# A change to a kernel

A Trainium2 kernel in Tile for eight cores. Each change is traced through the code before it is run; then its result is given, and at the end why.

## The inputs

From the reference program:

~~~python
kernel_name = 'mk_conv_preact_d4_conv_nchw64_d0df46'
~~~

The reference program's inputs, by name, type and shape, before any split over the cores:

~~~text
x: bfloat16 [4, 64, 256, 256]
L0_conv_w_in: bfloat16 [384, 64]
L0_conv_w_dw: bfloat16 [384, 1, 3, 3]
L0_conv_fft_filter: bfloat16 [384, 1, 1, 8, 5]
L0_conv_w_out: bfloat16 [64, 192]
L1_conv_kernel: bfloat16 [64, 64, 3, 3]
L2_conv_core: bfloat16 [64, 64, 1, 1]
L2_conv_periphery: bfloat16 [8]
L2_conv_threshold: bfloat16 [1]
L2_conv_scale: bfloat16 [1]
L3_conv_weights1: bfloat16 [64, 64, 16, 16, 2]
L3_conv_weights2: bfloat16 [64, 64, 16, 16, 2]
~~~

## The kernel

This version passes the check below. Parts that the changes do not touch are left out, as marked.

~~~python
import numpy as np
import ml_dtypes
import concourse.bass as bass
import concourse.tile as tile
from concourse import mybir
from concourse.kernels.custom_comms.mesh import tile_mesh_allgather_device, tile_mesh_alltoall_device
F32 = mybir.dt.float32
BF16 = mybir.dt.bfloat16
AF = mybir.ActivationFunctionType
OP = mybir.AluOpType
from concourse.libnrt import PhysicalAddress, get_dma_mask_from_physical, logical_to_physical_core_id
GROUPS = [list(range(8))]
# ... lines 13 to 18 left out
def _consts():
    bf = ml_dtypes.bfloat16
    c = {}
    ky, kx = np.meshgrid(np.arange(8), np.arange(5), indexing="ij")
    wk = np.where((kx == 0) | (kx == 4), 1.0, 2.0) / 64.0
    er, ec = np.meshgrid(np.arange(8), np.arange(8), indexing="ij")
    kb = np.zeros((40, 9, 64), np.float32)
# ... lines 26 to 32 left out
    perm = np.zeros((64, 64, 64), np.float32)
    for r in range(8):
        for cc in range(8):
# ... lines 36 to 59 left out
    ew = np.concatenate([np.cos(ang), -np.sin(ang)], 1)
# ... lines 61 to 63 left out
        for par in range(2):
# ... lines 65 to 70 left out
    eh = np.zeros((128, 2, 2, 32), np.float32)
    for hh in range(2):
        sl = slice(64 * hh, 64 * hh + 64)
# ... lines 74 to 78 left out
    ih = np.zeros((64, 128), np.float32)
# ... lines 80 to 82 left out
    jm = np.zeros((128, 128), np.float32)
# ... lines 84 to 88 left out
    ei = np.concatenate([f[:, None] * np.cos(ang.T), -f[:, None] * np.sin(ang.T)], 0)
# ... lines 90 to 96 left out
def to_rank(tc, cc, r, dst, src, sem, acquire):
    for arm in tc.SwitchCoreId([mybir.EngineType.Pool], n=128):
        me = arm.logical % 8
        if me != r:
            pa, mask = send_route(arm, r)
            cc.remote_dma(dst(me), src, remote_sem=sem, pid=pa.pnc, routing_id=pa.rid, dma_engine_mask=mask)
        else:
            total = 0
            for s in range(8):
                if s != r:
                    lg = arm.logical - me + s
                    ph = logical_to_physical_core_id(lg, arm.node_id_4)
                    total += bin(get_dma_mask_from_physical(ph, int(arm) % 128)).count("1")
            cc.wait_entry_barrier(synchronizes=acquire)
            cc.wait_inc(sem, total, acquire=acquire)
def kernel(tc, ins, outs):
# ... lines 113 to 116 left out
    hf = pid % 2
    pair = pid // 2
    is0 = pid == 0
    mm = nc.tensor.matmul
    V, S, G = nc.vector, nc.scalar, nc.gpsimd
    cst = {n: nc.inline_tensor(a, name="cst_" + n) for n, a in _consts().items()}
    gd = nc.dram_tensor("gspill", [192, 128, 306], BF16)
    from contextlib import ExitStack
    main = ExitStack()
    const = main.enter_context(tc.tile_pool(name="const", bufs=1))
    small = main.enter_context(tc.tile_pool(name="small", bufs=1))
    def ct(n, shape, dt):
        t = const.tile(shape, dt, name="c_" + n)
        nc.scalar.dma_start(out=t[:], in_=cst[n][:, :])
        return t
    identb = ct("identb", [128, 128], BF16)
# ... lines 133 to 136 left out
    V.tensor_copy(out=keep[:], in_=misc[:, bass.ds(hf * 3, 3)])
    def stats_exchange(idx, mv, psum_pool, nrep):
        st = small.tile([128, 2], F32, name=f"st{idx}")
        V.tensor_copy(out=st[:, 0:1], in_=mv[:, 0:1])
        V.scalar_tensor_tensor(out=st[:, 1:2], in0=mv[:, 0:1], scalar=mv[:, 0:1], in1=mv[:, 1:2], op0=OP.mult, op1=OP.add)
        ps = psum_pool.tile([2, 32], F32, name=f"stps{idx}", tag="stps")
        mm(ps[:], lhsT=st[:], rhs=grp[:], start=True, stop=True)
        mine = small.tile([2, 32], F32, name=f"mine{idx}")
        V.tensor_scalar_mul(out=mine[:], in0=ps[:], scalar1=1.0 / 8.0)
# ... lines 146 to 148 left out
    def group_scale(idx, every, psum_pool, eps=1e-5):
        sm = small.tile([2, 32], F32, name=f"sm{idx}")
# ... lines 151 to 161 left out
        ps = psum_pool.tile([128, 2], F32, name=f"exps{idx}", tag="stps")
        mm(ps[:], lhsT=ex[:].rearrange("p a b c -> p (a b c)"), rhs=identf[0:2, 0:2], start=True, stop=True)
        ms = small.tile([128, 2], F32, name=f"ms{idx}")
        V.tensor_copy(out=ms[:], in_=ps[:])
        return mean_rstd(idx, ms[:, 0:1], ms[:, 1:2], eps)
    def mean_rstd(idx, mean, ex2, eps):
        n = mean.shape[-1]
        var = small.tile([128, n], F32, name=f"var{idx}")
        V.tensor_tensor(out=var[:], in0=mean, in1=mean, op=OP.mult)
        V.tensor_tensor(out=var[:], in0=ex2, in1=var[:], op=OP.subtract)
        V.tensor_scalar(out=var[:], in0=var[:], scalar1=0.0, scalar2=eps, op0=OP.max, op1=OP.add)
        rstd = small.tile([128, n], F32, name=f"rstd{idx}")
        S.activation(out=rstd[:], in_=var[:], func=AF.Sqrt)
        V.reciprocal(out=rstd[:], in_=rstd[:])
# ... lines 176 to 188 stand in the diff
            for h in range(2):
                eng = nc.sync
                eng.dma_start(
                    out=xr[h * 64 : h * 64 + 64, r0 : r0 + 16, :],
                    in_=x[0, :, bass.ds(hf * 128 + (h * 64 + r0), 16), :],
# ... lines 194 to 200 left out
        V.bn_aggr(out=mv0[:], in_=bst[:].rearrange("p a b -> p (a b)"))
        every0 = stats_exchange("0", mv0, pps, 1)
        win = pp.tile([128, 3, 2, 64], BF16, name="win")
        wv = ins["L0_conv_w_in"][:, :].rearrange("(k p) c -> p k c", p=128)
# ... lines 205 to 216 left out
        kb = pp.tile([40, 9, 64], F32, name="kb")
# ... lines 218 to 245 left out
        V.tensor_tensor(out=uc[:, :, 1, :], in0=pt[:, :, 0, :], in1=pt[:, :, 1, :], op=OP.add)
        G.tensor_tensor(out=uc[:, :, 4, :], in0=pt[:, :, 1, :], in1=pt[:, :, 2, :], op=OP.add)
        V.tensor_tensor(out=uc[:, :, 0, :], in0=uc[:, :, 1, :], in1=pt[:, :, 2, :], op=OP.add)
        S.copy(out=uc[:, :, 2, :], in_=pt[:, :, 0, :])
        S.copy(out=uc[:, :, 3, :], in_=pt[:, :, 2, :])
        ua = pp.tile([64, 5, 384], F32, name="ua")
        V.tensor_tensor(out=ua[:], in0=uc[:, 0, :, :], in1=uc[:, 1, :, :], op=OP.add)
        G.tensor_tensor(out=ub[:, 4, :, :], in0=uc[:, 1, :, :], in1=uc[:, 2, :, :], op=OP.add)
        V.tensor_tensor(out=ub[:, 0, :, :], in0=ua[:], in1=uc[:, 2, :, :], op=OP.add)
# ... lines 255 to 260 stand in the diff
        nb = small.tile([128, 2], F32, name="nb0")
        V.tensor_scalar(out=nb[:, 0:1], in0=mean0, scalar1=rstd0[:], scalar2=-1.0, op0=OP.mult, op1=OP.mult)
        V.tensor_scalar(out=nb[:, 1:2], in0=mean0, scalar1=rk[:], scalar2=-1.0, op0=OP.mult, op1=OP.mult)
        for i in range(9):
            sc, bi = (rstd0, nb[:, 0:1]) if i < 8 else (rk, nb[:, 1:2])
            dst = xn[:, i, :, :].rearrange("p t (b r c) -> p (t b) r c", b=2, r=8)
            src = xr[:, 8 * i : 8 * i + 8, :].rearrange("p r (q c) -> p q r c", c=8)
            if i % 2:
# ... lines 269 to 375 stand in the diff
    kT = x1p.tile([128, 9, 64], F32, name="kT")
    with (
        tc.tile_pool(name="g2", bufs=2) as g2p,
# ... lines 379 to 407 stand in the diff
                    i0 = 8 * (u0 + 2 * q) + r
                    V.bn_stats(
# ... lines 410 to 415 stand in the diff
            nc.scalar.dma_start(
                out=kern[:, d, :, :], in_=ins["L1_conv_kernel"][:, :, :, :].rearrange("o i a b -> o i (a b)")
            )
        for t in range(9):
            ps = pps.tile([128, 64], F32, name="ktps", tag="ktps")
# ... lines 421 to 426 left out
        V.bn_aggr(out=mv1[:], in_=bst1[:].rearrange("p a b -> p (a b)"))
        every1 = stats_exchange("1", mv1, pps, 1)
        mean1, rstd1 = group_scale("1", every1, pps)
        for h in range(2):
            sl = slice(64 * h, 64 * h + 64)
            V.tensor_scalar_mul(out=w1[sl, :, sl], in0=kT[sl, :, :], scalar1=rstd1[sl, :])
        mhl1 = small.tile([128, 2], BF16, name="mhl1")
        V.tensor_copy(out=mhl1[:, 0:1], in_=mean1)
        V.tensor_tensor(out=mhl1[:, 1:2], in0=mean1, in1=mhl1[:, 0:1], op=OP.subtract)
# ... lines 436 to 440 left out
        V.tensor_copy(out=bt1[:], in_=bps[:])
        V.tensor_scalar(out=bias1[:], in0=bt1[:, 0:1], scalar1=bt1[:, 1:2], scalar2=-1.0, op0=OP.add, op1=OP.mult)
        V.tensor_tensor(out=w1[:, 4, :], in0=w1[:, 4, :], in1=identb[:], op=OP.add)
        def pads(idx, t, mean, colL, colR, top, bot):
            V.tensor_scalar(out=t[:, :, colL], in0=t[:, :, colL], scalar1=0.0, scalar2=mean, op0=OP.mult, op1=OP.add)
            V.tensor_scalar(out=t[:, :, colR], in0=t[:, :, colR], scalar1=0.0, scalar2=mean, op0=OP.mult, op1=OP.add)
            for m, rows in ((1, top), (2, bot)):
                mk = small.tile([128, 1], F32, name=f"mk{idx}{m}")
                V.tensor_scalar(out=mk[:], in0=keep[:, m : m + 1], scalar1=-1.0, scalar2=1.0, op0=OP.mult, op1=OP.add)
                V.tensor_tensor(out=mk[:], in0=mk[:], in1=mean, op=OP.mult)
                V.tensor_scalar(
                    out=t[:, rows, :], in0=t[:, rows, :], scalar1=keep[:, m : m + 1], scalar2=mk[:],
                    op0=OP.mult, op1=OP.add,
                )
        pads("1", x1, mean1, 14, 271, slice(5, 7), slice(71, 73))
    l2 = ExitStack()
    x2p = l2.enter_context(tc.tile_pool(name="x2p", bufs=1, side="right"))
    x2 = x2p.tile([128, 66, 258], BF16, name="x2")
# ... lines 459 to 464 stand in the diff
            ps = cps.tile([128, 2, 256], F32, name="c1", tag="c1")
            for t in range(9):
                dy, dx = t // 3 - 1, t % 3 - 1
                mm(
                    ps[:], lhsT=w1[:, t, :], rhs=x1[:, i + dy : i + dy + 2, 15 + dx : 271 + dx],
# ... lines 470 to 481 stand in the diff
    nc.scalar.dma_start(out=blk[:], in_=cst["blk"][:, :])
    prm = small.tile([128, 10], BF16, name="prm")
    for k, (n, m) in enumerate((("L2_conv_periphery", 8), ("L2_conv_threshold", 1), ("L2_conv_scale", 1))):
        lo = [0, 8, 9][k]
        nc.scalar.dma_start(out=prm[:, lo : lo + m], in_=ins[n][:].partition_broadcast(128))
    prf = small.tile([128, 10], F32, name="prf")
    V.tensor_copy(out=prf[:], in_=prm[:])
    thr = small.tile([128, 1], F32, name="thr")
# ... lines 490 to 509 stand in the diff
            nc.scalar.dma_start(out=core[:, d, :], in_=ins["L2_conv_core"][:, :, 0, 0])
        cT = x2p.tile([128, 64], F32, name="cT")
        ps = pps.tile([128, 64], F32, name="ctps", tag="ctps")
        mm(ps[:], lhsT=core[:].rearrange("o d i -> o (d i)"), rhs=identb[0:64, 0:64], start=True, stop=True)
        V.tensor_copy(out=cT[:], in_=ps[:])
        mv2 = small.tile([128, 2], F32, name="mv2")
        V.bn_aggr(out=mv2[:], in_=bst2[:].rearrange("p a b -> p (a b)"))
# ... lines 517 to 519 left out
        V.tensor_scalar_mul(out=cR[:], in0=cT[:], scalar1=rstd2[:])
        kk = [0, 1, 2, 3, None, 4, 5, 6, 7]
        for h in range(2):
            sl = slice(64 * h, 64 * h + 64)
# ... lines 524 to 528 left out
        V.tensor_copy(out=mhl2[:, 0:1], in_=mean2)
        V.tensor_tensor(out=mhl2[:, 1:2], in0=mean2, in1=mhl2[:, 0:1], op=OP.subtract)
# ... lines 531 to 535 left out
        V.tensor_copy(out=bt2[:], in_=bps[:])
        bias2 = small.tile([128, 2], F32, name="bias2")
        for j in range(2):
            V.tensor_scalar(
                out=bias2[:, j : j + 1], in0=bt2[:, j, 0:1], scalar1=bt2[:, j, 1:2], scalar2=-1.0,
                op0=OP.add, op1=OP.mult,
# ... lines 542 to 558 stand in the diff
            V.tensor_tensor(out=dif[:, 1, :, :], in0=xb, in1=xa, op=OP.subtract)
            V.tensor_tensor(out=dif[:, 2, :, 0:257], in0=xb[:, :, 1:258], in1=xa[:, :, 0:257], op=OP.subtract)
# ... lines 561 to 581 stand in the diff
                    mm(
                        pb[:], lhsT=w2[:, t, :], rhs=x2[:, i + dy : i + dy + 2, 1 + dx : 257 + dx],
                        start=(t == 0), stop=(t == 8),
# ... lines 585 to 590 left out
                V.scalar_tensor_tensor(
                    out=sel[:], in0=dv[:].rearrange("p a b -> p (a b)"), scalar=thr[:], in1=dl[:],
                    op0=OP.is_gt, op1=OP.mult,
                )
                ro = rb * RB + 2 * q
                V.scalar_tensor_tensor(
                    out=x3[:, ro : ro + 2, :].rearrange("p a b -> p (a b)"), in0=pa[:].rearrange("p a b -> p (a b)"),
# ... lines 598 to 645 stand in the diff
        for g in range(4):
            rps = rtps.tile([128, 4, 128], F32, name="rps", tag="rps")
            for k in range(4):
                for ri in range(2):
                    mm(
# ... lines 651 to 670 left out
    with tc.tile_pool(name="mixps", bufs=1, space=bass.MemoryType.PSUM) as mps:
        sm3 = small.tile([2, 4, 32], F32, name="sm3")
        ev4 = every3[:].rearrange("p (b h) f -> p b h f", h=2)
        V.tensor_tensor(out=sm3[:], in0=ev4[:, :, 0, :], in1=ev4[:, :, 1, :], op=OP.add)
# ... lines 675 to 685 left out
        V.tensor_copy(out=ms3[:], in_=eps3[:])
# ... lines 687 to 690 left out
        V.tensor_copy(out=dct[:, 0:1], in_=misc[:, 8:9])
        V.tensor_copy(out=dcm[:], in_=dct[:, bass.ds(pid, 1)])
        dcs = small.tile([128, 4], F32, name="dcs")
        V.tensor_scalar_mul(out=dcs[:], in0=mean3, scalar1=dcm[:])
        rv = recv[:].rearrange("p (b h) m -> p b h m", h=2)
        cmb = p3.tile([128, 4, 64], F32, name="cmb")
        V.tensor_tensor(out=cmb[:, :, 0:32], in0=rv[:, :, 0, 0:32], in1=rv[:, :, 1, 0:32], op=OP.add)
        V.tensor_tensor(out=cmb[:, :, 32:64], in0=rv[:, :, 0, 32:64], in1=rv[:, :, 1, 32:64], op=OP.subtract)
        V.tensor_tensor(out=cmb[:, :, 0], in0=cmb[:, :, 0], in1=dcs[:], op=OP.subtract)
# ... lines 700 to 706 left out
        V.tensor_copy(out=s2v[:, :, 0, :], in_=opv)
        V.tensor_copy(out=s2v[:, :, 1, 0:32], in_=opv[:, :, 0:32])
        V.tensor_scalar_mul(out=s2v[:, :, 1, 32:64], in0=opv[:, :, 32:64], scalar1=-1.0)
# ... lines 710 to 713 left out
    with tc.tile_pool(name="itps", bufs=2, space=bass.MemoryType.PSUM) as itps:
# ... lines 715 to 727 left out
        for g in range(16):
# ... lines 729 to 734 left out
            evac3(
                zt[:, :, :, g * 4 : g * 4 + 4].rearrange("p r h o -> p h r o"),
                ps[:].rearrange("p o (h r) -> p h r o", h=2),
            ) if False else None
            for h in range(2):
# ... lines 740 to 751 stand in the diff
            for q in range(RC // 2):
                ps = yps.tile([128, 512], F32, name="yp", tag="yp")
                for j in range(2):
                    r = rc * RC + 2 * q + j
                    mm(
# ... lines 757 to 759 left out
                r = rc * RC + 2 * q
                V.scalar_tensor_tensor(
# ... lines 762 to 777 stand in the diff
~~~

## The check

Each version is built for the chip and then run in the instruction-level simulator with its race detector on. The run must end, and the outputs must be finite and agree with the reference within bounds. A version can fail by a data race, a semaphore race, a deadlock, NaN or inf, wrong values, a read of memory that it has not written, or a refusal by the build. The simulator fills memory that was never written with NaN and refuses most reads of bytes that still belong to an earlier tile. Tile gives a tile its slot at its first write; tiles of one tag take their slots in the order in which the code first writes them, while other ready work may be reordered; a deadlock over slots is found when the kernel is built.

## Change 1, to the kernel above

~~~diff
--- before.py
+++ after.py
@@ -176,13 +176,110 @@
         return mean, rstd
     woutT = const.tile([96, 2, 64], BF16, name="woutT")
     l0 = ExitStack()
-    l0p = l0.enter_context(tc.tile_pool(name="l0", bufs=1))
+    l0r = ExitStack()
+    l0p = l0r.enter_context(tc.tile_pool(name="l0", bufs=1, side="right"))
     xn = l0p.tile([128, 9, 16, 128], BF16, name="xn")
     perm = l0p.tile([64, 64, 64], BF16, name="perm")
     nc.scalar.dma_start(out=perm[:], in_=cst["perm"][:, :].rearrange("p (a b) -> p a b", a=64))
     ub = l0p.tile([64, 5, 5, 384], BF16, name="ub")
     winT = l0p.tile([128, 384], BF16, name="winT")
-    with tc.tile_pool(name="prep", bufs=1) as pp, tc.tile_pool(name="prepps", bufs=2, space=bass.MemoryType.PSUM) as pps:
+    banks = l0.enter_context(tc.tile_pool(name="banks", bufs=8, space=bass.MemoryType.PSUM))
+    def bank(name):
+        return banks.tile([128, 512], F32, name=name, tag="bk")
+    class pps:
+        @staticmethod
+        def tile(shape, dt, name, tag):
+            return bank(name)[0 : shape[0], 0 : shape[1]]
+    NP = 16
+    NCLS = 2
+    ROT = [0, 64, 32, 96]
+    HP = NP // NCLS
+    wpool = l0.enter_context(tc.tile_pool(name="wts", bufs=1))
+    wts = []
+    for i in range(2):
+        wt = wpool.tile([128, 2 * NP, 256], BF16, name=f"wt{i}")
+        G.memset(wt[:], 0.0)
+        wts.append(wt)
+    def ctype(c, b):
+        lo, hi = 8 * b, 8 * b + 7
+        s = tuple(d for d in (-1, 0, 1) if lo <= c + d <= hi)
+        return {(-1, 0, 1): 0, (-1, 0): 1, (-1,): 2, (1,): 3, (0, 1): 4, (): None}[s]
+    def opos(r, c, cls):
+        if r >= 7:
+            n = (r - 7) * 16 + c - 1
+        elif c >= 15:
+            n = 32 + (r - 1) * 2 + c - 15
+        else:
+            n = 44 + (r - 1) * 14 + c - 1
+        return (n + ROT[cls]) % 128
+    def runs(r, c0, c1, cls):
+        out_ = []
+        for c in range(c0, c1 + 1):
+            p = opos(r, c, cls)
+            if out_ and out_[-1][1] + out_[-1][2] == p:
+                out_[-1][2] += 1
+            else:
+                out_.append([c, p, 1])
+        return out_
+    ev = [0]
+    ev_order = ["SV"]
+    def evac(out, in_):
+        e = ev_order[0][ev[0] % len(ev_order[0])]
+        ev[0] += 1
+        if e == "S":
+            S.copy(out=out, in_=in_)
+        else:
+            (V if e == "V" else G).tensor_copy(out=out, in_=in_)
+    def gen_chunk(ch):
+        p0 = ch * NP
+        wt = wts[ch % 2]
+        wv = wt[:].rearrange("p (s o) k -> p s o k", s=2)
+        def newps():
+            return bank("wps")[:].rearrange("p (c s o) -> p c s o", s=2, o=NP)
+        def gen(ps, pcol, r, c, a, b, qb):
+            mm(
+                ps[qb * 64 : qb * 64 + 64, pcol, :, :],
+                lhsT=perm[:, (r % 8) * 8 + c % 8, :],
+                rhs=ub[:, ctype(r, a), ctype(c, b), :].rearrange("p (s o) -> p s o", s=2)[:, :, p0 : p0 + NP],
+                start=True, stop=True,
+            )
+        for kt, rows in ((0, range(1, 9)), (1, range(7, 9))):
+            for r in rows:
+                ps = newps()
+                for c in range(1, 17):
+                    for b in range(2):
+                        if ctype(c, b) is not None:
+                            gen(ps, c - 1, r, c, kt, b, b)
+                for b, c0, c1 in ((0, 1, 8), (1, 7, 16)):
+                    sl = slice(64 * b, 64 * b + 64)
+                    if kt:
+                        q = 128 + (r - 7) * 16
+                        evac(
+                            wv[sl, :, :, q + c0 - 1 : q + c1],
+                            ps[sl, c0 - 1 : c1, :, :].rearrange("p c s o -> p s o c"),
+                        )
+                        continue
+                    for cls in range(NCLS):
+                        os_ = slice(cls * HP, cls * HP + HP)
+                        for c, p, n in runs(r, c0, c1, cls):
+                            evac(
+                                wv[sl, :, os_, p : p + n],
+                                ps[sl, c - 1 : c - 1 + n, :, os_].rearrange("p c s o -> p s o c"),
+                            )
+        ps = newps()
+        for j, r in enumerate(range(1, 9)):
+            for c in (15, 16):
+                gen(ps, j * 2 + c - 15, r, c, 0, 2, 0)
+        evac(wv[0:64, :, :, 224:236], ps[0:64, 0:12, :, :].rearrange("p c s o -> p s o c"))
+        ps2 = newps()
+        for j, r in enumerate(range(7, 9)):
+            for c in (15, 16):
+                gen(ps2, j * 2 + c - 15, r, c, 1, 2, 0)
+        for j in range(2):
+            q = j * 16 + 14
+            evac(wv[0:64, :, :, 160 + q : 162 + q], ps[0:64, 12 + 2 * j : 14 + 2 * j, :, :].rearrange("p c s o -> p s o c"))
+            evac(wv[0:64, :, :, 192 + q : 194 + q], ps2[0:64, 2 * j : 2 * j + 2, :, :].rearrange("p c s o -> p s o c"))
+    with tc.tile_pool(name="prep", bufs=1) as pp:
         xr = pp.tile([128, 72, 256], BF16, name="xr")
         for q in range(4):
             r0 = q * 16
@@ -255,6 +352,7 @@
         S.copy(out=ub[:, 1, :, :], in_=ua[:])
         S.copy(out=ub[:, 2, :, :], in_=uc[:, 0, :, :])
         S.copy(out=ub[:, 3, :, :], in_=uc[:, 2, :, :])
+        gen_chunk(0)
         mean0, rstd0 = group_scale("0", every0, pps)
         rk = small.tile([128, 1], F32, name="rk")
         V.tensor_tensor(out=rk[:], in0=rstd0[:], in1=keep[:, 0:1], op=OP.mult)
@@ -269,107 +367,135 @@
                 S.activation(out=dst, in_=src, func=AF.Identity, scale=sc[:], bias=bi)
             else:
                 V.tensor_scalar(out=dst, in0=src, scalar1=sc[:], scalar2=bi, op0=OP.mult, op1=OP.add)
-    def ctype(c, b):
-        lo, hi = 8 * b, 8 * b + 7
-        s = tuple(d for d in (-1, 0, 1) if lo <= c + d <= hi)
-        return {(-1, 0, 1): 0, (-1, 0): 1, (-1,): 2, (1,): 3, (0, 1): 4, (): None}[s]
-    NP = 16
     with (
-        tc.tile_pool(name="wts", bufs=1) as wpool,
-        tc.tile_pool(name="yb", bufs=2) as ypool,
+        tc.tile_pool(name="yb", bufs=1) as ypool,
         tc.tile_pool(name="gb", bufs=2) as gpool,
-        tc.tile_pool(name="evps", bufs=2, space=bass.MemoryType.PSUM) as evps,
-        tc.tile_pool(name="fps", bufs=2, space=bass.MemoryType.PSUM) as fps,
     ):
-        wts = []
         ybs = []
-        for i in range(2):
-            wt = wpool.tile([128, 2 * NP, 4, 128], BF16, name=f"wt{i}")
-            (V if i == 0 else G).memset(wt[:], 0.0)
-            wts.append(wt)
-            yb = wpool.tile([128, 2 * NP, 19, 18], BF16, name=f"yb{i}")
+        for i in range(3):
+            yb = ypool.tile([128, 2 * NP, 19, 18], BF16, name=f"yb{i}")
             G.memset(yb[:, :, :, 0], 0.0)
             G.memset(yb[:, :, :, 17], 0.0)
             G.memset(yb[:, :, 18, :], 0.0)
             ybs.append(yb)
-        ev = [0]
-        def evac(out, in_):
-            ev[0] += 1
-            if ev[0] % 2:
-                S.copy(out=out, in_=in_)
-            else:
-                V.tensor_copy(out=out, in_=in_)
-        for ch in range(192 // NP):
+        def win_chunks(ch):
             p0 = ch * NP
-            wt, yb = wts[ch % 2], ybs[ch % 2]
             wrhs = [
-                winT[h * 64 : h * 64 + 64, :].rearrange("p (s o) -> p s o", s=2)[:, :, p0 : p0 + NP] for h in range(2)
+                winT[h * 64 : h * 64 + 64, :].rearrange("p (s o) -> p s o", s=2)[:, :, p0 : p0 + 2 * NP]
+                for h in range(2)
             ]
             for i in range(9):
-                pss = [evps.tile([128, 16, 2, NP], F32, name=f"yps{h}", tag=f"ev{h}") for h in range(2)]
-                for t in range(16):
+                for th in range(2):
+                    pss = [bank(f"yps{h}")[:].rearrange("p (t s o) -> p t s o", t=8, s=2) for h in range(2)]
+                    for t in range(8):
+                        for h in range(2):
+                            lhs = xn[h * 64 : h * 64 + 64, i, th * 8 + t, :]
+                            mm(pss[h][:, t, :, :], lhsT=lhs, rhs=wrhs[h], start=True, stop=True)
                     for h in range(2):
-                        lhs = xn[h * 64 : h * 64 + 64, i, t, :]
-                        mm(pss[h][:, t, :, :], lhsT=lhs, rhs=wrhs[h], start=True, stop=True)
-                for h in range(2):
-                    u = (1 + i if i < 8 else 0) if h == 0 else (9 + i if i < 8 else 17)
-                    evac(yb[:, :, u, 1:17], pss[h][:].rearrange("p t s o -> p (s o) t"))
-            def gen(ps, pcol, r, c, a, b, qb):
-                rt = ctype(r, a)
-                cc = ctype(c, b)
+                        u = (1 + i if i < 8 else 0) if h == 0 else (9 + i if i < 8 else 17)
+                        for d in range(2):
+                            yv = ybs[(ch + d) % 3][:].rearrange("p (s o) a b -> p s o a b", s=2)
+                            evac(
+                                yv[:, :, :, u, 1 + 8 * th : 9 + 8 * th],
+                                pss[h][:, :, :, d * NP : d * NP + NP].rearrange("p t s o -> p s o t"),
+                            )
+        def fused_chunk(ch):
+            p0 = ch * NP
+            wt, yb = wts[ch % 2], ybs[ch % 3]
+            gt = gpool.tile([128, NP, 306], BF16, name="gt")
+            own = (slice(0, 18), slice(0, 17))
+            below = (slice(1, 19), slice(0, 17))
+            nxt = (slice(0, 18), slice(1, 18))
+            nxtb = (slice(1, 19), slice(1, 18))
+            queues = [[] for _ in range(4)]
+            sets = []
+            for st_ in range(NP // 2):
+                c2, j = st_ % (NCLS // 2), st_ // (NCLS // 2)
+                sets.append([(2 * c2 + d, (2 * c2 + d) * HP + j) for d in range(2)])
+                for s in range(2):
+                    for d, (cls, o) in enumerate(sets[-1]):
+                        g0 = ROT[cls] // 32
+                        for g in range(4):
+                            todo = [(g * 32, own)]
+                            if g == g0:
+                                todo += [(128, below), (160, nxt), (192, nxtb)]
+                            elif g == (g0 + 1) % 4:
+                                todo += [(224, nxt)]
+                            for n, (w0, win) in enumerate(todo):
+                                queues[g].append((st_, s, d, s * NP + o, w0, win, n == 0, n == len(todo) - 1))
+            left = {}
+            for q in queues:
+                for t in q:
+                    left[t[0:3]] = left.get(t[0:3], 0) + 1
+            ges = {}
+            heads, clock, live = [0] * 4, [0] * 4, {}
+            cur = 0
+            while cur < len(sets):
+                best = None
+                for g in range(4):
+                    if heads[g] < len(queues[g]) and queues[g][heads[g]][0] <= cur + 1:
+                        if best is None or clock[g] < clock[best]:
+                            best = g
+                st_, s, d, o, w0, win, first, last = queues[best][heads[best]]
+                heads[best] += 1
+                clock[best] += 1
+                if (st_, s, d) not in live:
+                    live[st_, s, d] = bank(f"f{s}{d}")[:, 0:306].rearrange("p (a b) -> p a b", a=18)
+                ps = live[st_, s, d]
                 mm(
-                    ps[qb * 64 : qb * 64 + 64, pcol, :, :],
-                    lhsT=perm[:, (r % 8) * 8 + c % 8, :],
-                    rhs=ub[:, rt, cc, :].rearrange("p (s o) -> p s o", s=2)[:, :, p0 : p0 + NP],
-                    start=True, stop=True,
-                )
-            for kt, rows in ((0, range(1, 9)), (1, range(7, 9))):
-                for r in rows:
-                    ps = evps.tile([128, 16, 2, NP], F32, name="wps", tag=f"ev{r % 2}")
-                    for c in range(1, 17):
-                        for b in range(2):
-                            if ctype(c, b) is not None:
-                                gen(ps, c - 1, r, c, kt, b, b)
-                    pc = (r - 1) * 16
-                    evac(wt[0:64, :, kt, pc : pc + 8], ps[0:64, 0:8, :, :].rearrange("p c s o -> p (s o) c"))
-                    evac(wt[64:128, :, kt, pc + 6 : pc + 16], ps[64:128, 6:16, :, :].rearrange("p c s o -> p (s o) c"))
-            for kt, a, rows in ((2, 0, range(1, 9)), (3, 1, range(7, 9))):
-                nr = len(rows)
-                ps = evps.tile([128, 16, 2, NP], F32, name="wps", tag=f"ev{kt % 2}")
-                for j, r in enumerate(rows):
-                    for c in (15, 16):
-                        gen(ps, j * 2 + c - 15, r, c, a, 2, 0)
-                for cc in range(2):
-                    r0 = rows[0] - 1
-                    evac(
-                        wt[0:64, :, kt, :].rearrange("p o (r c) -> p o r c", c=16)[:, :, r0 : r0 + nr, 14 + cc],
-                        ps[0:64, 0 : 2 * nr, :, :].rearrange("p (r c) s o -> p c (s o) r", c=2)[:, cc, :, :],
+                    ps[best * 32 : best * 32 + 32], lhsT=wt[:, o, w0 : w0 + 32], rhs=yb[:, o, win[0], win[1]],
+                    start=first, stop=last, tile_position=(0, best * 32),
+                )
+                left[st_, s, d] -= 1
+                if s == 0 and left[st_, 0, d] == 0:
+                    ges[st_, d] = gpool.tile([128, 306], BF16, name="ge", tag="ge", bufs=4)
+                    S.activation(out=ges[st_, d][:], in_=live[st_, 0, d].rearrange("p a b -> p (a b)"), func=AF.Gelu)
+                if left[st_, 0, d] == 0 and left[st_, 1, d] == 0:
+                    V.tensor_tensor(
+                        out=gt[:, sets[st_][d][1], :], in0=live[st_, 1, d].rearrange("p a b -> p (a b)"),
+                        in1=ges[st_, d][:], op=OP.mult,
                     )
-            gt = gpool.tile([128, NP, 306], BF16, name="gt")
-            for j in range(NP):
-                pso = []
-                for s in range(2):
-                    o = s * NP + j
-                    ps = fps.tile([128, 18, 17], F32, name=f"f{s}", tag=f"f{s}")
-                    mm(ps[:], lhsT=wt[:, o, 0, :], rhs=yb[:, o, 0:18, 0:17], start=True, stop=False)
-                    mm(ps[:], lhsT=wt[:, o, 1, :], rhs=yb[:, o, 1:19, 0:17], start=False, stop=False)
-                    mm(ps[:], lhsT=wt[:, o, 2, :], rhs=yb[:, o, 0:18, 1:18], start=False, stop=False)
-                    mm(ps[:], lhsT=wt[:, o, 3, :], rhs=yb[:, o, 1:19, 1:18], start=False, stop=True)
-                    pso.append(ps)
-                ge = gpool.tile([128, 306], BF16, name="ge", tag="ge", bufs=3)
-                S.activation(out=ge[:], in_=pso[0][:].rearrange("p a b -> p (a b)"), func=AF.Gelu)
-                V.tensor_tensor(out=gt[:, j, :], in0=pso[1][:].rearrange("p a b -> p (a b)"), in1=ge[:], op=OP.mult)
-            nc.sync.dma_start(out=gd[p0 : p0 + NP, :, :].rearrange("o p n -> p o n"), in_=gt[:])
+                while cur < len(sets) and not any(left[cur, s_, d_] for s_ in range(2) for d_ in range(2)):
+                    cur += 1
+            for cls in range(NCLS):
+                q0 = ROT[cls]
+                for lo, hi in ((q0, 128), (0, q0)):
+                    if lo < hi:
+                        nc.sync.dma_start(
+                            out=gd[p0 + cls * HP : p0 + cls * HP + HP, (lo - q0) % 128 : (lo - q0) % 128 + hi - lo, :].rearrange("o p n -> p o n"),
+                            in_=gt[lo:hi, cls * HP : cls * HP + HP, :],
+                        )
+        def reload(pool, k, r):
+            g2 = pool.tile([96, 16, 306], BF16, name=f"g2{k}", tag=f"g2{k}")
+            for c, p, n in runs(r + 1, 1, 16, 0):
+                nc.sync.dma_start(out=g2[:, c - 1 : c - 1 + n, :], in_=gd[k * 96 : k * 96 + 96, p : p + n, :])
+            return g2
+        g2st = ExitStack()
+        NCK = 192 // NP
+        ev_order[0] = "SV"
+        win_chunks(0)
+        for ch in range(NCK):
+            if ch + 1 < NCK:
+                gen_chunk(ch + 1)
+            if ch + 2 == NCK:
+                l0r.close()
+                g2a = g2st.enter_context(tc.tile_pool(name="g2a", bufs=2, side="right"))
+                xres = g2a.tile([128, 80, 272], BF16, name="xres", bufs=1)
+                G.memset(xres[:, :, 0:15], 0.0)
+                G.memset(xres[:, :, 271:272], 0.0)
+                nc.scalar.dma_start(out=xres[0:64, 7:80, 15:271], in_=x[0, :, bass.ds(hf * 128, 73), :])
+                nc.scalar.dma_start(out=xres[64:128, 0:71, 15:271], in_=x[0, :, bass.ds(hf * 128 + 57, 71), :])
+                nc.scalar.dma_start(out=xres[0:64, 0:7, 15:271], in_=x[0, :, bass.ds(hf * 121, 7), :])
+                nc.scalar.dma_start(out=xres[64:128, 71:80, 15:271], in_=x[0, :, bass.ds(hf * 119 + 128, 9), :])
+                pre = [reload(g2a, 0, r) for r in range(2)]
+            fused_chunk(ch)
+            if ch % 2 == 0 and ch + 2 < NCK:
+                win_chunks(ch + 2)
     l0.close()
+    wmp = main.enter_context(tc.tile_pool(name="wmp", bufs=1))
     x12 = ExitStack()
     x1p = x12.enter_context(tc.tile_pool(name="x1p", bufs=1))
     x1 = x1p.tile([128, 80, 272], BF16, name="x1")
-    G.memset(x1[:, :, 0:15], 0.0)
-    G.memset(x1[:, :, 271:272], 0.0)
-    nc.scalar.dma_start(out=x1[0:64, 7:80, 15:271], in_=x[0, :, bass.ds(hf * 128, 73), :])
-    nc.scalar.dma_start(out=x1[64:128, 0:71, 15:271], in_=x[0, :, bass.ds(hf * 128 + 57, 71), :])
-    nc.scalar.dma_start(out=x1[0:64, 0:7, 15:271], in_=x[0, :, bass.ds(hf * 121, 7), :])
-    nc.scalar.dma_start(out=x1[64:128, 71:80, 15:271], in_=x[0, :, bass.ds(hf * 119 + 128, 9), :])
     bst1 = small.tile([128, 32, 6], F32, name="bst1")
     w1 = x1p.tile([128, 9, 128], BF16, name="w1")
     G.memset(w1[:], 0.0)
@@ -379,29 +505,27 @@
         tc.tile_pool(name="wops", bufs=2, space=bass.MemoryType.PSUM) as wops,
     ):
         x1v = x1[:].rearrange("p (u r) (t c) -> p u r t c", r=8, c=16)
+        xrv = xres[:].rearrange("p (u r) (t c) -> p u r t c", r=8, c=16)
         for r in range(8):
-            gk = []
-            for k in range(2):
-                g2 = g2p.tile([96, 16, 306], BF16, name=f"g2{k}", tag=f"g2{k}")
-                nc.sync.dma_start(out=g2[:], in_=gd[k * 96 : k * 96 + 96, r * 16 : r * 16 + 16, :])
-                gk.append(g2)
+            gk = [pre[r] if r < 2 else reload(g2a, 0, r), reload(g2p, 1, r)]
             for cg in range(4):
                 ps = wops.tile([128, 4, 512], F32, name="wo_ps", tag="wo_ps")
                 for j in range(4):
                     c = cg * 4 + j
-                    for h in range(2):
-                        for k in range(2):
+                    for k in range(3):
+                        for h in range(2):
                             mm(
                                 ps[h * 64 : h * 64 + 64, j, 0:170],
-                                lhsT=woutT[:, k, :],
-                                rhs=gk[k][:, c, h * 136 : h * 136 + 170],
-                                start=(k == 0), stop=(k == 1),
+                                lhsT=woutT[:, k, :] if k < 2 else identb[:, h * 64 : h * 64 + 64],
+                                rhs=gk[k][:, c, h * 136 : h * 136 + 170] if k < 2 else xrv[:, :, r, :, c],
+                                start=(k == 0), stop=(k == 2),
                             )
-                for j in range(4):
-                    dst = x1v[:, :, r, :, cg * 4 + j]
-                    V.tensor_tensor(
-                        out=dst, in0=ps[:, j, 0:170].rearrange("p (u t) -> p u t", t=17), in1=dst, op=OP.add
-                    )
+                dst = x1v[:, :, r, :, cg * 4 : cg * 4 + 4]
+                src = ps[:, :, 0:170].rearrange("p j (u t) -> p u t j", t=17)
+                if cg == 3:
+                    V.tensor_copy(out=dst, in_=src)
+                else:
+                    S.copy(out=dst, in_=src)
             u0 = 0 if r == 7 else 1
             for q in range(4):
                 for e in range(1):
@@ -410,6 +534,7 @@
                         out=bst1[:, r * 4 + q, :],
                         in_=x1[:].rearrange("p (u r) c -> p u r c", r=8)[:, u0 + 2 * q : u0 + 2 * q + 2, r, 15:271],
                     )
+    g2st.close()
     with tc.tile_pool(name="p1ps", bufs=2, space=bass.MemoryType.PSUM) as pps:
         kern = x1p.tile([64, 2, 64, 9], BF16, name="kern")
         for d in range(2):
@@ -459,6 +584,23 @@
     V.memset(x2[:, :, 0:1], 0.0)
     V.memset(x2[:, :, 257:258], 0.0)
     bst2 = small.tile([128, 32, 6], F32, name="bst2")
+    wrst = ExitStack()
+    wrp = wrst.enter_context(tc.tile_pool(name="wrp", bufs=1, side="right"))
+    wm = wmp.tile([128, 64, 128], BF16, name="wm")
+    if True:
+        for tb in range(2):
+            wr = wrp.tile([128, 64, 2, 16, 2], BF16, name=f"wr{tb}")
+            src = ins[f"L3_conv_weights{tb + 1}"]
+            for d in range(2):
+                nc.sync.dma_start(out=wr[d * 64 : d * 64 + 64], in_=src[:, :, :, :, :])
+            wmv = wm[:].rearrange("p (par tb kx) o -> p par tb kx o", par=2, tb=2)
+            for par in range(2):
+                def wsl(sl, ri):
+                    return wr[sl, :, par, :, ri].rearrange("p o k -> p k o")
+                G.tensor_copy(out=wmv[0:64, par, tb, :, 0:64], in_=wsl(slice(0, 64), 0))
+                G.tensor_copy(out=wmv[0:64, par, tb, :, 64:128], in_=wsl(slice(0, 64), 1))
+                G.tensor_scalar_mul(out=wmv[64:128, par, tb, :, 0:64], in0=wsl(slice(64, 128), 1), scalar1=-1.0)
+                G.tensor_copy(out=wmv[64:128, par, tb, :, 64:128], in_=wsl(slice(64, 128), 0))
     with tc.tile_pool(name="c1ps", bufs=4, space=bass.MemoryType.PSUM) as cps:
         for q in range(33):
             i = 6 + 2 * q
@@ -470,12 +612,12 @@
                     start=(t == 0), stop=(t == 8),
                 )
             S.activation(out=x2[:, 2 * q : 2 * q + 2, 1:257], in_=ps[:], func=AF.Identity, bias=bias1[:])
-    for q in range(32):
-        V.bn_stats(out=bst2[:, q, :], in_=x2[:, 1 + 2 * q : 3 + 2 * q, 1:257])
+            if q:
+                V.bn_stats(out=bst2[:, q - 1, :], in_=x2[:, 2 * q - 1 : 2 * q + 1, 1:257])
     x12.close()
+    wrst.close()
     x3p = main.enter_context(tc.tile_pool(name="x3p", bufs=1))
     x3 = x3p.tile([128, 64, 256], BF16, name="x3")
-    wm = x3p.tile([128, 64, 128], BF16, name="wm")
     w2 = x2p.tile([128, 10, 128], BF16, name="w2")
     G.memset(w2[:], 0.0)
     blk = x2p.tile([128, 128], BF16, name="blk")
@@ -490,20 +632,6 @@
     V.tensor_tensor(out=thr[:], in0=prf[:, 8:9], in1=prf[:, 9:10], op=OP.mult)
     blks = x2p.tile([128, 128], BF16, name="blks")
     V.tensor_scalar_mul(out=blks[:], in0=blk[:], scalar1=prf[:, 9:10])
-    with tc.tile_pool(name="wraw", bufs=1) as wrp:
-        for tb in range(2):
-            wr = wrp.tile([128, 64, 2, 16, 2], BF16, name="wr", tag="wr")
-            src = ins[f"L3_conv_weights{tb + 1}"]
-            for d in range(2):
-                nc.sync.dma_start(out=wr[d * 64 : d * 64 + 64], in_=src[:, :, :, :, :])
-            wmv = wm[:].rearrange("p (par tb kx) o -> p par tb kx o", par=2, tb=2)
-            for par in range(2):
-                def wsl(sl, ri):
-                    return wr[sl, :, par, :, ri].rearrange("p o k -> p k o")
-                G.tensor_copy(out=wmv[0:64, par, tb, :, 0:64], in_=wsl(slice(0, 64), 0))
-                G.tensor_copy(out=wmv[0:64, par, tb, :, 64:128], in_=wsl(slice(0, 64), 1))
-                G.tensor_scalar_mul(out=wmv[64:128, par, tb, :, 0:64], in0=wsl(slice(64, 128), 1), scalar1=-1.0)
-                G.tensor_copy(out=wmv[64:128, par, tb, :, 64:128], in_=wsl(slice(64, 128), 0))
     with tc.tile_pool(name="p2ps", bufs=2, space=bass.MemoryType.PSUM) as pps:
         core = x2p.tile([64, 2, 64], BF16, name="core")
         for d in range(2):
@@ -542,17 +670,52 @@
             )
         V.tensor_tensor(out=w2[:, 9, :], in0=w2[:, 9, :], in1=identb[:], op=OP.add)
         pads("2", x2, mean2, 0, 257, slice(0, 1), slice(65, 66))
+    def c3(n, shape):
+        t = x3p.tile(shape, BF16, name="c_" + n)
+        nc.scalar.dma_start(out=t[:], in_=cst[n][:, :])
+        return t
+    ew, eh, ih, jm, ei = (
+        c3("ew", [128, 64]), c3("eh", [128, 128]), c3("ih", [64, 128]), c3("jm", [128, 128]), c3("ei", [32, 256])
+    )
+    ev3 = [0]
+    def evac3(out, in_):
+        ev3[0] += 1
+        if ev3[0] % 2:
+            S.copy(out=out, in_=in_)
+        else:
+            V.tensor_copy(out=out, in_=in_)
+    qs = x3p.tile([128, 64, 32], BF16, name="qs")
+    def row_dft(rg):
+        qps = dps.tile([128, 8, 32], F32, name="qps", tag="qps")
+        for h4 in range(4):
+            xps = dps.tile([128, 2, 2, 128], F32, name="xps", tag="xps")
+            xt = l2t.tile([128, 2, 2, 128], BF16, name="xt", tag="xt")
+            for r in range(2):
+                for cb in range(2):
+                    mm(
+                        xps[:, r, cb, :], lhsT=x3[:, rg * 8 + h4 * 2 + r, cb * 128 : cb * 128 + 128],
+                        rhs=identb[:], start=True, stop=True,
+                    )
+            S.copy(out=xt[:], in_=xps[:])
+            for r in range(2):
+                for cb in range(2):
+                    mm(
+                        qps[:, h4 * 2 + r, :], lhsT=xt[:, r, cb, :], rhs=ew[:, cb * 32 : cb * 32 + 32],
+                        start=(cb == 0), stop=(cb == 1),
+                    )
+        V.tensor_copy(out=qs[:, rg * 8 : rg * 8 + 8, :], in_=qps[:])
     bst3 = small.tile([128, 32, 6], F32, name="bst3")
     RB = 8
     with (
         tc.tile_pool(name="sq", bufs=2) as sqp,
-        tc.tile_pool(name="l2t", bufs=3) as l2t,
+        tc.tile_pool(name="l2t", bufs=2) as l2t,
         tc.tile_pool(name="l2ps", bufs=2, space=bass.MemoryType.PSUM) as l2ps,
+        tc.tile_pool(name="dps", bufs=1, space=bass.MemoryType.PSUM) as dps,
     ):
         for rb in range(64 // RB):
             i0 = 1 + rb * RB
-            dif = sqp.tile([128, 4, RB + 1, 258], BF16, name="dif", tag="dif")
-            sq = sqp.tile([128, 4, RB + 1, 258], BF16, name="sq", tag="sq")
+            dif = sqp.tile([128, 4, RB + 1, 258], BF16, name="dif", tag="dif", bufs=3)
+            sq = dif
             xa = x2[:, i0 - 1 : i0 + RB, :]
             xb = x2[:, i0 : i0 + RB + 1, :]
             V.tensor_tensor(out=dif[:, 0, :, 0:257], in0=xa[:, :, 1:258], in1=xa[:, :, 0:257], op=OP.subtract)
@@ -561,21 +724,17 @@
             V.tensor_tensor(out=dif[:, 3, :, 1:258], in0=xb[:, :, 0:257], in1=xa[:, :, 1:258], op=OP.subtract)
             for k, (a, b) in enumerate(((0, 257), (0, 258), (0, 257), (1, 258))):
                 S.activation(out=sq[:, k, :, a:b], in_=dif[:, k, :, a:b], func=AF.Square, scale=rstd2[:])
+            sm = sqp.tile([128, 4, RB, 256], BF16, name="sm", tag="sm")
+            for k, (ra, ca, cb) in enumerate(((1, 1, 0), (0, 1, 1), (0, 1, 0), (0, 1, 2))):
+                (V if k == 3 else G).tensor_tensor(
+                    out=sm[:, k], in0=sq[:, k, 1 : RB + 1, ca : ca + 256], in1=sq[:, k, ra : ra + RB, cb : cb + 256],
+                    op=OP.add,
+                )
             for q in range(RB // 2):
                 i = i0 + 2 * q
-                l = 1 + 2 * q
                 dv = l2ps.tile([128, 2, 256], F32, name="dv", tag="dv")
-                pieces = [
-                    (0, l, 1), (0, l, 0),
-                    (1, l, 1), (1, l - 1, 1),
-                    (2, l, 1), (2, l - 1, 0),
-                    (3, l, 1), (3, l - 1, 2),
-                ]
-                for n, (k, rr, c0) in enumerate(pieces):
-                    mm(
-                        dv[:], lhsT=blks[:], rhs=sq[:, k, rr : rr + 2, c0 : c0 + 256],
-                        start=(n == 0), stop=(n == 7),
-                    )
+                for k in range(4):
+                    mm(dv[:], lhsT=blks[:], rhs=sm[:, k, 2 * q : 2 * q + 2, :], start=(k == 0), stop=(k == 3))
                 pb = l2ps.tile([128, 2, 256], F32, name="pb", tag="pb")
                 for t in range(9):
                     dy, dx = t // 3 - 1, t % 3 - 1
@@ -598,48 +757,16 @@
                     scalar=bias2[:, 1:2], in1=sel[:], op0=OP.add, op1=OP.add,
                 )
                 V.bn_stats(out=bst3[:, ro // 2, :], in_=x3[:, ro : ro + 2, :].rearrange("p a b -> p (a b)"))
+            if rb:
+                row_dft(rb - 1)
+        row_dft(64 // RB - 1)
     l2.close()
     l3 = ExitStack()
     p3 = l3.enter_context(tc.tile_pool(name="l3", bufs=1))
-    def c3(n, shape):
-        t = p3.tile(shape, BF16, name="c_" + n)
-        nc.scalar.dma_start(out=t[:], in_=cst[n][:, :])
-        return t
-    ew, eh, ih, jm, ei = (
-        c3("ew", [128, 64]), c3("eh", [128, 128]), c3("ih", [64, 128]), c3("jm", [128, 128]), c3("ei", [32, 256])
-    )
-    ev3 = [0]
-    def evac3(out, in_):
-        ev3[0] += 1
-        if ev3[0] % 2:
-            S.copy(out=out, in_=in_)
-        else:
-            V.tensor_copy(out=out, in_=in_)
     mv3 = small.tile([128, 2], F32, name="mv3")
     V.bn_aggr(out=mv3[:], in_=bst3[:].rearrange("p a b -> p (a b)"))
     with tc.tile_pool(name="p3ps", bufs=1, space=bass.MemoryType.PSUM) as pps:
         every3 = stats_exchange("3", mv3, pps, 1)
-    qs = p3.tile([128, 64, 32], BF16, name="qs")
-    with tc.tile_pool(name="x3t", bufs=3) as x3tp, tc.tile_pool(name="ftps", bufs=2, space=bass.MemoryType.PSUM) as ftps:
-        for rg in range(8):
-            qps = ftps.tile([128, 8, 32], F32, name="qps", tag="qps")
-            for half4 in range(2):
-                xps = ftps.tile([128, 4, 2, 128], F32, name="xps", tag="xps")
-                xt = x3tp.tile([128, 4, 2, 128], BF16, name="xt", tag="xt")
-                for r in range(4):
-                    for cb in range(2):
-                        mm(
-                            xps[:, r, cb, :], lhsT=x3[:, rg * 8 + half4 * 4 + r, cb * 128 : cb * 128 + 128],
-                            rhs=identb[:], start=True, stop=True,
-                        )
-                evac3(xt[:], xps[:])
-                for r in range(4):
-                    for cb in range(2):
-                        mm(
-                            qps[:, half4 * 4 + r, :], lhsT=xt[:, r, cb, :], rhs=ew[:, cb * 32 : cb * 32 + 32],
-                            start=(cb == 0), stop=(cb == 1),
-                        )
-            evac3(qs[:, rg * 8 : rg * 8 + 8, :], qps[:])
     rs = p3.tile([128, 16, 128], BF16, name="rs")
     send = p3.tile([128, 8, 64], F32, name="send")
     with tc.tile_pool(name="rtps", bufs=2, space=bass.MemoryType.PSUM) as rtps:
@@ -740,12 +867,11 @@
                 evac3(zt[:, :, h, g * 4 : g * 4 + 4].rearrange("p r o -> p o r"), ps[:, :, h * 64 : h * 64 + 64])
     RC = 8
     NCH = 64 // RC
-    bigs = [nc.dram_tensor(f"big{i}", [8, 128, RC * 256], BF16) for i in range(NCH)]
     outv = out[:, :, :, :].rearrange("b c (f h r) w -> b f h c (r w)", f=2, h=2)
     with (
-        tc.tile_pool(name="fin", bufs=4) as finp,
+        tc.tile_pool(name="fin", bufs=3) as finp,
+        tc.tile_pool(name="gat", bufs=3) as gatp,
         tc.tile_pool(name="yps", bufs=3, space=bass.MemoryType.PSUM) as yps,
-        tc.collective(replica_groups=GROUPS, shared_outs=[bg[:, :, :] for bg in bigs], sems=NCH) as cc,
     ):
         for rc in range(NCH):
             fin = finp.tile([128, RC * 256], BF16, name="fin", tag="fin")
@@ -762,16 +888,18 @@
                     out=fin[:, q * 512 : q * 512 + 512], in0=ps[:], scalar=1.0 / 64.0,
                     in1=x3[:, r : r + 2, :].rearrange("p a b -> p (a b)"), op0=OP.mult, op1=OP.add,
                 )
-            to_rank(tc, cc, 0, lambda s: bigs[rc][s, :, :], fin[:], cc.sems[rc], [bigs[rc][:, :, :]])
             w0, w1_ = rc * RC * 256, (rc + 1) * RC * 256
             for h in range(2):
                 (nc.sync if h else nc.scalar).dma_start(
                     out=outv[0, 0, h, :, w0:w1_], in_=fin[h * 64 : h * 64 + 64, :], cond=is0
                 )
+            gat = gatp.tile([128, 7, RC * 256], BF16, name="gat", tag="gat")
+            with tc.collective(replica_groups=GROUPS, shared_outs=[gat[:]], sems=1, alternate_barrier_sems=True) as cc:
+                to_rank(tc, cc, 0, lambda s: gat[:, s - 1, :], fin[:], cc.sems[0], [gat[:]])
             for s in range(1, 8):
-                nc.sync.dma_start(
-                    out=outv[s // 2, s % 2, :, :, w0:w1_],
-                    in_=bigs[rc][s, :, :].rearrange("(h c) n -> h c n", h=2), cond=is0,
-                )
+                for h in range(2):
+                    (nc.sync if h else nc.scalar).dma_start(
+                        out=outv[s // 2, s % 2, h, :, w0:w1_], in_=gat[h * 64 : h * 64 + 64, s - 1, :], cond=is0
+                    )
     l3.close()
     main.close()
~~~

### Trace

1. The hunks, in order.
   - L0 set-up: `l0p` moves to the right side under `l0r`. A PSUM pool `banks` (8 slots, tag "bk") opens, and `pps` becomes a shim over it. `wts` shrinks to [128, 32, 256], and `gen_chunk` is new.
   - Prep: `gen_chunk(0)` is inserted.
   - Main loop: three `yb`, two-chunk `win_chunks`, `fused_chunk` with four 32-column tiles, `reload`, an early `l0r.close()`, and `xres`.
   - L1: the residual enters through `identb` in PSUM, and x1 is stored by S or V.
   - Conv1: `wm` preparation moves here, and `bn_stats` moves into the loop.
   - L2: constants and `qs` move to `x3p`; `row_dft` is fused in; Square runs in place; `sm` holds pair sums.
   - Output: SBUF `gat` and one collective per `rc` replace the DRAM `bigs`.

2. Weight positions. `opos` gives r>=7 n=0..31; c>=15 with r<7 n=32..43; the rest 44..127 (r=6, c=14: 44+70+13=127). `ROT` 0 or 64 is added mod 128. For class 1, n=63 lands on 127 and n=64 on 0, and `runs` splits there because 128 is not 0. kt=1 goes to columns 128..159 in n order. For nxt, the first 12 PSUM columns are r=1..6 and go to 224:236; r=7,8 go to 160+14 and 160+30, and `ps2` to 192+q. The rest stays zero from `G.memset(wt[:], 0.0)`. PSUM reads are c=1..8 for b=0 and 7..16 for b=1, exactly where `ctype` is not None, so nothing unwritten is read.

3. Fused matmuls. Class 0 has g0=0 and class 1 has g0=2. Group g0 receives own, 128, 160 and 192; the next group receives own and 224. Those match n=0..31 and n=32..43 after rotation. Does one group's `start=first` clear another's partial sum in the same bank? The Trainium skill states that the clear covers the bank on the 32-partition quadrants written. Each g writes exactly one quadrant, and within a queue one (st,s,d) runs first-to-last before the next. The bank also differs per (s,d). Different column tiles may access one bank concurrently, by the same skill's PSUM page.

4. Slot deadlock in `banks`? There are eight sets; each uses 4 tiles, and the loop admits sets up to `cur + 1`, so 8 at most. `cur` advances only after all four `left` values are zero, by which time both Gelu and both multiplies are emitted. Set cur+2 therefore waits only on earlier instructions. `ge` has 4 buffers for two tiles in each of two sets. `gen_chunk` and `win_chunks` hold two at a time. If s=1 finishes first, the multiply is emitted right after the Gelu when s=0 finishes, and only once.

5. Buffer rotation. `win_chunks(0)` fills yb0 and yb1. After fused(0), `win_chunks(2)` fills yb2 and yb0, while fused(1) reads yb1. After fused(8), `win_chunks(10)` fills yb1 and yb2 (10%3=1, 11%3=2). Row 18 and columns 0 and 17 are memset; rows 0..17 are all written, with u=0 and u=17 from i=8. PSUM per tile is 8*2*32=512 fp32, one bank.

6. Does `l0r.close()` come too early? It runs at ch=10, after `gen_chunk(11)`, and `win_chunks(10)` was already emitted at ch=8. No later line reads xn, perm, ub or winT. g2a takes 43520+19584=63104 B against the 65024 B released. `pre` reads gd[0:96], chunks 0..5, already emitted.

7. Spill order: class 1 writes gt[64:128] to gd 0:64 and gt[0:64] to 64:128, undoing the rotation. `reload` uses `runs(r + 1, 1, 16, 0)`, the unrotated map. Tag g20 has two slots; r=2 reuses r=0's after that row's matmuls, emitted earlier.

8. Residual. `identb[:, h*64:h*64+64]` selects channel h*64+m into output partition h*64+m. The rhs `xrv[:, :, r, :, c]` is 10x17=170 elements for a flat 170-wide output. A shape check that demands equal dims would object; no printed line shows such a check, and the element counts agree. x1 is written everywhere: u=10, r=8, t=17, c=16. xres is zero in columns 0..14 and 271, and its four DMAs cover all 80 rows. `wops` takes 2x4=8 banks after `banks` is closed.

9. Conv1: at q, `bn_stats` reads x2 rows 2q-1 and 2q, written at q-1 and q; slot q-1 equals the old index. Last, q=32 fills 31. `wr` has two separate names and closes before x2p; `wm` lives in `wmp`, opened before x12, so the left stack closes in order.

10. L2 sums. For k=0 the old pair (l,1),(l,0) becomes rows 1.., columns 1 and 0; k=1..3 match with ra=0 and columns 1, 0, 2. Written ranges cover them: k=2 stops at 257, k=3 starts at 1. In-place Square uses identical access patterns. The bf16 sum adds one rounding before `is_gt`; a few elements near the threshold may flip, a small risk to agreement.

11. PSUM in L2: dv, pb and pa at two each make 6 (pa's tile line is left out), plus qps and xps make 8. SBUF: dif 55728, sm 32768, x2p about 38000, x3p about 38300, wm 16384 and l2t about 10000 come near 191 KB decimal against about 208 KiB, leaving about 20 KB for const and small. `row_dft(rb-1)` reads rows already written; each qps row finishes its cb pair before the next start, so clearing the bank's bits harms nothing.

12. Output. `gat` takes 3*28672=86016 B, fin 12288, x3p and wm about 55 KB; room remains. Could a sender overwrite a `gat` slot that rank 0 still stores from? At rc=3 slot 0 returns; the collective is opened with `shared_outs=[gat[:]]`, and rank 0's `wait_entry_barrier` and `wait_inc` carry `acquire=[gat[:]]`. The entry barrier is what makes senders wait for rank 0's slot. Destinations s-1 run 0..6. Other cores skip the stores by `cond=is0`.

13. Semaphores: each collective has one sem, waited for the full total by rank 0. Could rc+1's increments meet rc's wait? `alternate_barrier_sems=True` separates neighbouring barriers, and a send for rc+1 needs rank 0's entry to rc+1. How the ready signal and data sem are recycled is not printed, so this remains the least certain place.

14. Weighing: indices, slots, banks and lifetimes close. No certain fault appears. Riskiest is the per-chunk collective into reused `gat`, closed on the printed lines by `shared_outs=[gat[:]]` with the entry barrier; the extra bf16 rounding and the unprinted users of the `pps` shim come next. The forecast is a pass.

Verdict before the run: it passes the check (chance of passing: 69 in 100).

### Result

The version passed the check.

## Why change 1 passed

A near version was refused by the build:

~~~text
ValueError: Not enough space for pool "l2t" with 6 kb per partition, max_allocated=0 in MemoryType.SB. There was 4.65625 kb per partition left
Pool allocated at kernel.py:671
~~~

From that version to this one (the hunks that bear on the fault; 8 others are left out):

~~~diff
--- before.py
+++ after.py
@@ -665,15 +671,50 @@
         V.tensor_tensor(out=w2[:, 9, :], in0=w2[:, 9, :], in1=identb[:], op=OP.add)
         pads("2", x2, mean2, 0, 257, slice(0, 1), slice(65, 66))
+    def c3(n, shape):
+        t = x3p.tile(shape, BF16, name="c_" + n)
+        nc.scalar.dma_start(out=t[:], in_=cst[n][:, :])
+        return t
+    ew, eh, ih, jm, ei = (
+        c3("ew", [128, 64]), c3("eh", [128, 128]), c3("ih", [64, 128]), c3("jm", [128, 128]), c3("ei", [32, 256])
+    )
+    ev3 = [0]
+    def evac3(out, in_):
+        ev3[0] += 1
+        if ev3[0] % 2:
+            S.copy(out=out, in_=in_)
+        else:
+            V.tensor_copy(out=out, in_=in_)
+    qs = x3p.tile([128, 64, 32], BF16, name="qs")
+    def row_dft(rg):
+        qps = dps.tile([128, 8, 32], F32, name="qps", tag="qps")
+        for h4 in range(4):
+            xps = dps.tile([128, 2, 2, 128], F32, name="xps", tag="xps")
+            xt = l2t.tile([128, 2, 2, 128], BF16, name="xt", tag="xt")
+            for r in range(2):
+                for cb in range(2):
+                    mm(
+                        xps[:, r, cb, :], lhsT=x3[:, rg * 8 + h4 * 2 + r, cb * 128 : cb * 128 + 128],
+                        rhs=identb[:], start=True, stop=True,
+                    )
+            S.copy(out=xt[:], in_=xps[:])
+            for r in range(2):
+                for cb in range(2):
+                    mm(
+                        qps[:, h4 * 2 + r, :], lhsT=xt[:, r, cb, :], rhs=ew[:, cb * 32 : cb * 32 + 32],
+                        start=(cb == 0), stop=(cb == 1),
+                    )
+        V.tensor_copy(out=qs[:, rg * 8 : rg * 8 + 8, :], in_=qps[:])
     bst3 = small.tile([128, 32, 6], F32, name="bst3")
     RB = 8
     with (
         tc.tile_pool(name="sq", bufs=2) as sqp,
-        tc.tile_pool(name="l2t", bufs=3) as l2t,
+        tc.tile_pool(name="l2t", bufs=2) as l2t,
         tc.tile_pool(name="l2ps", bufs=2, space=bass.MemoryType.PSUM) as l2ps,
+        tc.tile_pool(name="dps", bufs=1, space=bass.MemoryType.PSUM) as dps,
     ):
         for rb in range(64 // RB):
             i0 = 1 + rb * RB
-            dif = sqp.tile([128, 4, RB + 1, 258], BF16, name="dif", tag="dif")
-            sq = sqp.tile([128, 4, RB + 1, 258], BF16, name="sq", tag="sq")
+            dif = sqp.tile([128, 4, RB + 1, 258], BF16, name="dif", tag="dif", bufs=3)
+            sq = dif
             xa = x2[:, i0 - 1 : i0 + RB, :]
             xb = x2[:, i0 : i0 + RB + 1, :]
~~~

The place that the message names is SBUF in the second layer's loop. The near version kept `dif` and `sq` as two tags of two buffers each. One [128, 4, 9, 258] BF16 tile is 18576 B, 18592 B with Tile's padding to 32 B, so the two tags took four such tiles, beside 32768 B of `sm`. When `l2t` then asked for 6 kb, 4.65625 kb was left and the build refused it.

The line that keeps this version right is `sq = dif`, with `bufs=3` on `dif`: three tiles in place of four give back 18592 B, or 18.15625 kb. Moving the constants (1408 B) and `qs` (4096 B) into `x3p` takes 5.375 kb of that. About 17.44 kb then stands before `l2t`. The old 6 kb at three buffers means 2 kb per buffer; adding `xt` (1 kb) at `bufs=2` gives 6 kb again. It fits with about 11.4 kb to spare, if the left-out tiles are unchanged.

Sharing bytes is safe in the code: each `Square` writes `sq[:, k, :, a:b]` over exactly the `dif[:, k, :, a:b]` it reads, and only the `sm` sums read it afterwards. The limit comes from the message.

The refusal came at build time, so the near version was never run, and it says nothing about the collective or about `alternate_barrier_sems=True`.

On a chip. No chip run of this version is shown, and a pass in the simulator leaves that open.

The trace in hindsight. The forecast was right, and step 11 holds the deciding sum, though the trace ranked the collective as riskiest. Step 11 has one false figure, "l2t about 10000": the near message's 6 kb at three buffers gives 2048 B per buffer, and with `xt` at 1024 B two buffers make 6144 B. The slip was on the safe side. Step 12's "The entry barrier is what makes senders wait for rank 0's slot" rested on a guess: no printed line shows how a sender is held. The same step says that both waits carry `acquire=[gat[:]]`, but the code gives the barrier `synchronizes=acquire`; only `wait_inc` takes `acquire=`, and it holds rank 0's later reads and writes of `gat`. Step 13 left semaphore recycling open, and steps 8 and 11 leaned on an unprinted shape check and the left-out `pa` tile. The pass settles all of these for the simulator: the shape was accepted, PSUM fitted, and no race was reported.

To carry over. When a change moves tiles into longer-lived pools or fuses a stage into a nearly full loop, add up every pool open at that loop, and check that any tile reused in place is overwritten only by the instruction that last needs its old values.
